# A change to a kernel

A Trainium2 kernel in raw Bass. Each change is traced through the code before it is run; then its result is given, and at the end why.

## The inputs

From the reference program:

~~~python
kernel_name = 'mk_macaron_d1_jaxref_r8_5b4eb3'
~~~

The reference program's inputs, by name, type and shape:

~~~text
L0_attn_u: float32 [8, 512, 128]
L0_attn_W_in: float32 [296, 128]
L0_attn_conv_w: float32 [160, 1, 4]
L0_attn_conv_b: float32 [160]
L0_attn_dt_bias: float32 [8]
L0_attn_A_log: float32 [8]
L0_attn_Dskip: float32 [8]
L0_attn_ln_w: float32 [256]
L0_attn_ln_b: float32 [256]
L0_attn_W_out: float32 [128, 256]
L0_ffn_router_w: float32 [128, 8]
L0_ffn_router_b: float32 [8]
L0_ffn_routed_w1: float32 [8, 128, 64]
L0_ffn_routed_w3: float32 [8, 128, 64]
L0_ffn_routed_w2: float32 [8, 64, 128]
L0_ffn_shared_w1: float32 [2, 128, 64]
L0_ffn_shared_w3: float32 [2, 128, 64]
L0_ffn_shared_w2: float32 [2, 64, 128]
~~~

## The kernel

This version passes the check below. Parts that the changes do not touch are left out, as marked.

~~~python
import concourse.bass as bass
from concourse import mybir
from contextlib import ExitStack
F32 = mybir.dt.float32
F32R = mybir.dt.float32r
BF16 = mybir.dt.bfloat16
ALU = mybir.AluOpType
ACT = mybir.ActivationFunctionType
AX = mybir.AxisListType
P = 128
B, L, D = 8, 512, 128
SEQ_TILES = L // P
TILES = B * SEQ_TILES
E, H, SHARED, TOP = 8, 64, 2, 2
PAIRS = (E + SHARED) // 2
EPS = 1e-5
HEADS, HDIM, STATE, TAPS = 8, 16, 16, 4
CHUNK = 32
BLOCKS = P // CHUNK
CHUNKS = L // CHUNK
HALF = HEADS * HDIM
HGROUPS = HEADS // BLOCKS
GATE_STEP = P // TOP
ARTANH = [1.0 / (2 * k + 1) for k in range(8)]
class Own:
    def __init__(self, engine, sem, base, most):
        self.engine, self.sem, self.base, self.most, self.n = engine, sem, base, most, 0
    def mark(self, instruction):
        self.n += 1
        instruction.then_inc(self.sem, 1)
    def ready(self):
        if self.n:
            self.engine.wait_ge(self.sem, self.base + self.n)
    def link(self, instruction):
        self.mark(instruction)
        self.ready()
    def close(self):
        assert self.n == self.most, self.n
def settle(engine, sem):
    engine.sem_inc(sem, 1)
def split_mm(pe, out, w_hi, w_lo, x_hi, x_lo, start, stop):
    pe.matmul(out, w_hi, x_hi, start=start, stop=False)
    pe.matmul(out, w_hi, x_lo, start=False, stop=False)
    return pe.matmul(out, w_lo, x_hi, start=False, stop=stop)
def run_steps(engine, step):
    step(0, 0, True, False)
    with engine.Fori(0, B // 2 - 1) as k:
        step(k * 2 + 1, 1, False, False)
        step(k * 2 + 2, 0, False, False)
    step(B - 1, 1, False, True)
class Norm:
    def __init__(self, nc, R, ctx, tag):
        def sb(name, shape):
            return [ctx.enter_context(nc.sbuf_tensor(f"{tag}_{name}{p}", shape, F32)) for p in range(2)]
        self.X, self.mhalf, self.settled = R["X"], R["mhalf"], R["settled"]
# ... lines 56 to 61 stand in the diff
        for p in range(2):
            dve.memset(self.mv[p][:, :, 2], EPS)
    def x(self, s, t):
        return self.X[:, bass.ds(s * SEQ_TILES + t, 1), :]
    def stats(self, dve, s):
        for t in range(SEQ_TILES):
            i = dve.bn_stats(self.stats_of[:, t, :], self.x(s, t))
        i.then_inc(self.own, 1)
    def moments(self, dve, s, p, tiles=range(SEQ_TILES)):
        for t in tiles:
            if t == 0:
                dve.wait_ge(self.own, s * 2 + 1)
                settle(dve, self.settled)
            i = dve.bn_aggr(self.mv[p][:, t, 0:2], self.stats_of[:, t, :])
            if t == SEQ_TILES - 1:
                i.then_inc(self.own, 1)
    def variance(self, dve, s, p):
        dve.wait_ge(self.own, s * 2 + 2)
        dve.tensor_reduce(self.ve[p][:, :], self.mv[p][:, :, 1:3], AX.X, ALU.add).then_inc(self.ve_ready, 1)
# ... lines 81 to 102 stand in the diff
    return a.rearrange("p (o e) -> p o e", o=1).to_broadcast([P, SEQ_TILES, E])
class Gates:
    OPS = 18
    def __init__(self, routing, dve, s, p, bank):
        self.r, self.dve, self.s, self.p, self.bank = routing, dve, s, p, bank
        self.own = Own(dve, routing.gate_own, s * self.OPS, self.OPS)
    def chain(self, instruction_of):
        self.own.ready()
        self.own.mark(instruction_of())
    def logits(self):
        self.dve.wait_ge(self.r.logits_ready, self.s + 1)
        v = self.bank[:, 0:SEQ_TILES * 2 * E].rearrange("p (t k e) -> p t k e", k=2, e=E)
        self.chain(lambda: self.dve.tensor_tensor(self.r.biased[:, :, :], v[:, :, 0, :], over_tiles(self.r.R["router_b"][:, :]), ALU.add))
        self.chain(lambda: self.dve.tensor_tensor(self.r.lg[0][:, :, :], v[:, :, 1, :], self.r.biased[:, :, :], ALU.add))
    def largest(self, k):
        self.chain(lambda: self.dve.tensor_reduce(self.r.top[:, k, :], self.r.lg[k][:, :, :], AX.X, ALU.max))
    def equal(self, k):
        self.chain(lambda: self.dve.tensor_tensor(self.r.eq[:, :, :], self.r.lg[k][:, :, :], over_experts(self.r.top[:, k, :]), ALU.is_equal))
    def order(self):
        self.chain(lambda: self.dve.tensor_tensor(self.r.key[:, :, :], self.r.eq[:, :, :], over_tiles(self.r.R["order"]), ALU.mult))
    def first_of(self):
        self.chain(lambda: self.dve.tensor_reduce(self.r.km[:, :], self.r.key[:, :, :], AX.X, ALU.max))
    def mark(self, k):
        self.chain(lambda: self.dve.tensor_tensor(self.r.one[:, :, k, :], self.r.key[:, :, :], over_experts(self.r.km[:, :]), ALU.is_equal))
    def remove(self):
        self.chain(lambda: self.dve.scalar_tensor_tensor(self.r.lg[1][:, :, :], self.r.one[:, :, 0, :], -3.0e38, self.r.lg[0][:, :, :],
                                                    ALU.mult, ALU.add))
    def distance(self):
        self.own.ready()
        self.dve.tensor_tensor(self.r.dm[:, :], self.r.top[:, 1, :], self.r.top[:, 0, :], ALU.subtract).then_inc(self.r.dm_ready, 1)
    def denominator(self):
        self.dve.wait_ge(self.r.ed_ready, self.s + 1)
        self.chain(lambda: self.dve.tensor_reduce(self.r.den[:, :], self.r.ed[:, :, :], AX.X, ALU.add))
    def weights(self):
        self.chain(lambda: self.dve.reciprocal(self.r.gk[:, :, 0], self.r.den[:, :]))
        self.chain(lambda: self.dve.tensor_tensor(self.r.gk[:, :, 1], self.r.ed[:, :, 0], self.r.gk[:, :, 0], ALU.mult))
    def parts(self):
        self.chain(lambda: self.dve.tensor_copy(self.r.gparts[:, :, :, 0], self.r.gk[:, :, :]))
        self.chain(lambda: self.dve.tensor_tensor(self.r.gparts[:, :, :, 1], self.r.gk[:, :, :], self.r.gparts[:, :, :, 0], ALU.subtract))
    def place(self):
        self.own.ready()
        N = SEQ_TILES * TOP
        self.dve.tensor_tensor(self.r.spots[self.p][:, :, :].rearrange("p t (k w e) -> p (t k) w e", k=TOP, e=E)[:, :, 0:2, :],
                          self.r.one[:, :, :, :].rearrange("p t k (o e) -> p (t k) o e", o=1).to_broadcast([P, N, 2, E]),
                          self.r.gparts[:, :, :, :].rearrange("p t k (w o) -> p (t k) w o", o=1).to_broadcast([P, N, 2, E]),
                          ALU.mult).then_inc(self.r.spots_ready, 1)
        self.own.close()
class Routing:
    def __init__(self, nc, R, ctx, tag, norm):
        def sb(name, shape, dt=F32):
            return ctx.enter_context(nc.sbuf_tensor(f"{tag}_{name}", shape, dt))
        self.R, self.norm = R, norm
        self.xh = [sb(f"xh{p}", [P, L], F32R) for p in range(2)]
        self.xl = [sb(f"xl{p}", [P, L], F32R) for p in range(2)]
        self.biased, self.eq = sb("biased", [P, SEQ_TILES, E]), sb("eq", [P, SEQ_TILES, E])
        self.key = sb("key", [P, SEQ_TILES, E])
        self.lg = [sb(f"lg{k}", [P, SEQ_TILES, E]) for k in range(TOP)]
        self.one = sb("one", [P, SEQ_TILES, TOP, E])
        self.top, self.km = sb("top", [P, TOP, SEQ_TILES]), sb("km", [P, SEQ_TILES])
        self.dm, self.ed, self.den = sb("dm", [P, SEQ_TILES]), sb("ed", [P, SEQ_TILES, 2]), sb("den", [P, SEQ_TILES])
        self.gk = sb("gk", [P, SEQ_TILES, TOP])
        self.gparts = sb("gparts", [P, SEQ_TILES, TOP, 2], F32R)
        self.spots = R["spots"]
# ... lines 166 to 170 left out
    def x_turn(self, pe, s, p, bank):
        pe.wait_ge(self.norm.xn_ready, s + 1)
        for t in range(SEQ_TILES):
            i = pe.transpose(bank[:, t * P:(t + 1) * P], self.norm.xn[p][:, t, :], self.R["ident"])
# ... lines 175 to 192 left out
def ffn_phase(nc, tag, R, norm, routing, next_norm, loading, weights, signals, out_dram, constant_columns=()):
    X, ident = R["X"], R["ident"]
    with ExitStack() as ctx:
        def sb(name, shape, dt=F32):
            return ctx.enter_context(nc.sbuf_tensor(f"{tag}_{name}", shape, dt))
# ... lines 198 to 240 left out
        def _(pool):
# ... lines 242 to 247 left out
            if loading:
                pool.wait_ge(loading.core_in, 16)
                norm.power(pool, 0, 0)
                loading.pool_router(pool)
                norm.power(pool, 1, 1)
                routing.softmax_power(pool, 0)
                loading.pool_down(pool)
            def step(s, p, first, last):
                if not first:
                    low_part(s - 1, 4)
                low_part(s, 0)
                if not last:
                    norm.power(pool, s + 2, p)
                low_part(s, 1)
                if last and next_norm:
                    next_norm.power(pool, 0, 0)
                low_part(s, 2)
                if not last:
                    routing.softmax_power(pool, s + 1)
                if last and next_norm:
                    next_norm.power(pool, 1, 1)
                low_part(s, 3)
            run_steps(pool, step)
        @block.scalar
        def _(act):
            def gates_out(s, p):
                act.wait_ge(gTp_ready, s + 1)
                act.activation(gT[p][:, :], PB[:, :], ACT.Copy).then_inc(gT_ready, 1)
            def silu(s, p, c):
                n, b = chunk(s, c), buf(p, c)
                act.wait_ge(up_ready, n + 1)
                act.wait_ge(prod_ready, n - 1 + CREDIT[prod_ready])
                act.activation(sil[b][:, :], PG[b][:, :], ACT.Silu).then_inc(sil_ready, 1)
            def high_part(s, c):
                hidden_written(act, s, c)
                act.wait_ge(down_done, chunk(s, c) + 1 - PAIRS + CREDIT[down_done])
                act.activation(hh[c][:, :], h[c][:, :], ACT.Copy).then_inc(hh_ready, 1)
            def out_copy(s):
                act.wait_ge(down_done, chunk(s, PAIRS) + CREDIT[down_done])
                act.wait_ge(back_ready, s + CREDIT[back_ready])
                act.activation(oT[:, :], PD[:, :], ACT.Copy).then_inc(oT_ready, 1)
            act.sem_inc(oT_ready, CREDIT[oT_ready])
            if loading:
                loading.scalar_loads(act)
                signals.start(act, signals.scalar)
                loading.scalar_router(act)
                loading.scalar_gate(act)
                routing.x_high(act, 0, 0, PT)
                loading.scalar_weights(act)
            def step(s, p, first, last):
                gates_late = first and loading
                silu(s, p, 0)
                if not last:
                    routing.x_high(act, s + 1, 1 - p, PT)
                if not first:
                    high_part(s - 1, 4)
                if not gates_late:
                    gates_out(s, p)
                silu(s, p, 1)
                if gates_late:
                    gates_out(s, p)
                high_part(s, 0)
                silu(s, p, 2)
                high_part(s, 1)
                if not first:
# ... lines 313 to 322 stand in the diff
            def product(s, p, c):
                n, b = chunk(s, c), buf(p, c)
                dve.wait_ge(sil_ready, n + 1)
                if c == 0:
                    dve.wait_ge(hl_ready, n + 1 - PAIRS + CREDIT[hl_ready])
                out = h[0] if c == 0 else pr[b]
                dve.tensor_tensor(out[:, :], sil[b][:, :], PU[b][:, :], ALU.mult).then_inc(prod_ready, 1)
            def gated(s, p, c):
                n, b = chunk(s, c), buf(p, c)
                dve.wait_ge(prod_ready, n + 1 + CREDIT[prod_ready])
                dve.wait_ge(bc_ready, s * ROUTED + c)
                dve.wait_ge(hl_ready, n + 1 - PAIRS + CREDIT[hl_ready])
                dve.tensor_tensor(h[c][:, :], pr[b][:, :], PB[:, :], ALU.mult).then_inc(h_ready, 1)
            def residual(s):
                dve.wait_ge(back_ready, s + 1 + CREDIT[back_ready])
                seq = X[:, bass.ds(s * SEQ_TILES, SEQ_TILES), :]
                dve.tensor_tensor(seq, seq, PT[:, :].rearrange("p (t d) -> p t d", d=D), ALU.add).then_inc(x_done, 1)
            for one_sem in (prod_ready, x_done):
                dve.sem_inc(one_sem, CREDIT[one_sem])
            if loading:
                dve.memset(X[:, TILES:, :], 0.0)
                for one in constant_columns:
                    one.clear(dve)
                for p in range(2):
                    dve.memset(spots[p][:, :, :], 0.0)
                weights.clear(dve)
                signals.start(dve, signals.vector)
                for s in range(2):
                    dve.wait_ge(loading.x_loaded[s], 16)
                    norm.stats(dve, s)
                    norm.moments(dve, s, s)
                    norm.variance(dve, s, s)
                    if s == 0:
                        norm.apply(dve, 0, 0)
                routing.x_low(dve, 0, 0, PT)
                loading.vector_up(dve, 0)
                loading.vector_up(dve, 1)
                dve.wait_ge(loading.core_in, 16)
                dve.wait_ge(loading.router_in, 32)
                g = Gates(routing, dve, 0, 0, PS)
                g.logits()
                g.largest(0)
                norm.apply(dve, 1, 1, [0])
                g.equal(0)
                norm.apply(dve, 1, 1, [1])
                g.order()
                norm.apply(dve, 1, 1, [2])
                g.first_of()
                norm.apply(dve, 1, 1, [3])
                g.mark(0)
                g.remove()
                g.largest(1)
                g.distance()
                g.equal(1)
                g.order()
                g.first_of()
                g.mark(1)
                g.denominator()
                g.weights()
                g.parts()
                g.place()
                dve.wait_ge(loading.x_loaded[2], 16 * (B - 2))
            else:
                g = routing.begun
                g.denominator()
                g.weights()
                g.parts()
                g.place()
            def step(s, p, first, last):
                if last:
                    ahead = next_norm is not None
                    product(s, p, 0)
                    if ahead:
                        next_norm.stats(dve, 0)
                    product(s, p, 1)
                    if ahead:
                        next_norm.moments(dve, 0, 0)
                    gated(s, p, 1)
                    if ahead:
                        next_norm.variance(dve, 0, 0)
                        next_norm.stats(dve, 1)
                    product(s, p, 2)
                    if ahead:
                        next_norm.moments(dve, 1, 1)
                    gated(s, p, 2)
                    if ahead:
                        next_norm.variance(dve, 1, 1)
                    product(s, p, 3)
                    residual(s - 1)
# ... lines 412 to 419 stand in the diff
                norm.stats(dve, s + 2)
                routing.x_low(dve, s + 1, 1 - p, PT)
                norm.moments(dve, s + 2, p)
                product(s, p, 1)
                norm.variance(dve, s + 2, p)
                gated(s, p, 1)
# ... lines 426 to 440 stand in the diff
                if not first:
                    residual(s - 1)
                g.equal(1)
                gated(s, p, 3)
                g.distance()
                g.order()
                g.first_of()
                g.mark(1)
                product(s, p, 4)
                g.denominator()
                g.weights()
                gated(s, p, 4)
                g.parts()
                g.place()
                if first and weights:
                    weights.taps(dve)
            run_steps(dve, step)
            dve.wait_ge(hh_ready, chunk(B - 1, 4) + 1)
            dve.wait_ge(hl_ready, chunk(B - 1, 4) + CREDIT[hl_ready])
            dve.tensor_tensor(hl[4][:, :], h[4][:, :], hh[4][:, :], ALU.subtract).then_inc(hl_ready, 1)
            residual(B - 1)
        @block.tensor
        def _(pe):
            def four(out, src, done):
                for t in range(SEQ_TILES):
                    i = pe.transpose(out(slice(t * P, (t + 1) * P)), src(t), ident)
                i.then_inc(done, 1)
            def gates_turn(s, p):
                pe.wait_ge(spots_ready, s + 1)
                four(lambda cols: PB[:, cols], lambda t: spots[p][:, t, :], gTp_ready)
            def up(s, p, c):
                n, b = chunk(s, c), buf(p, c)
                pe.wait_ge(prod_ready, n - 1 + CREDIT[prod_ready])
                cols = slice(c * P, (c + 1) * P)
                split_mm(pe, PG[b][:, :], R["wg_hi"][:, cols], R["wg_lo"][:, cols], xh[p][:, :], xl[p][:, :], True, True)
                split_mm(pe, PU[b][:, :], R["wu_hi"][:, cols], R["wu_lo"][:, cols], xh[p][:, :], xl[p][:, :], True, True)\
                    .then_inc(up_ready, 1)
            def gates_spread(s, p, c):
                if c == 1:
                    pe.wait_ge(gT_ready, s + 1)
                else:
                    pe.wait_ge(h_ready, s * ROUTED + c - 1)
                pe.matmul(PB[:, :], R["spread_gates"][:, (c - 1) * P:c * P], gT[p][:, :], start=True, stop=True)\
                    .then_inc(bc_ready, 1)
            def down(s, c):
                pe.wait_ge(hl_ready, chunk(s, c) + 1 + CREDIT[hl_ready])
                if c == 0:
                    pe.wait_ge(oT_ready, s + CREDIT[oT_ready])
                cols = slice(c * P, (c + 1) * P)
                split_mm(pe, PD[:, :], R["wd_hi"][:, cols], R["wd_lo"][:, cols], hh[c][:, :], hl[c][:, :],
                         c == 0, c == PAIRS - 1).then_inc(down_done, 1)
            def back(s):
                pe.wait_ge(oT_ready, s + 1 + CREDIT[oT_ready])
                four(lambda cols: PT[:, cols], lambda t: oT[:, t * P:(t + 1) * P], back_ready)
            for one_sem in (down_done, back_ready):
                pe.sem_inc(one_sem, CREDIT[one_sem])
            if loading:
                signals.start(pe, signals.tensor)
                pe.wait_ge(loading.core_in, 16)
                routing.x_turn(pe, 0, 0, PT)
                pe.wait_ge(loading.router_split, 1)
                routing.router(pe, 0, 0, PS)
                pe.wait_ge(loading.up_split, 2)
            def step(s, p, first, last):
                gates_late = first and loading
                up(s, p, 0)
                if not last:
# ... lines 508 to 524 left out
                if not last:
# ... lines 526 to 573 left out
    def sb(name, shape, dt=F32):
        return ctx.enter_context(nc.sbuf_tensor(name, shape, dt))
# ... lines 576 to 588 left out
class Loading:
# ... lines 590 to 605 left out
        for w, which, loaded in ((self.wg, "w1", self.wg_in), (self.wu, "w3", self.wu_in)):
# ... lines 607 to 627 left out
    def scalar_weights(self, act):
# ... lines 629 to 632 left out
        act.activation(self.wd_half[:, :], self.wd[:, :], ACT.Copy, scale=0.5).then_inc(self.halved, 1)
# ... lines 634 to 652 left out
class MambaWeights:
    def __init__(self, nc, R, ins, ctx):
        def sb(name, shape, dt=F32):
            R[name] = ctx.enter_context(nc.sbuf_tensor(name, shape, dt))
            return R[name]
# ... lines 658 to 726 left out
    def taps(self, engine):
        engine.wait_ge(self.rows_in, self.loads[0])
        for t in range(TAPS):
            engine.tensor_scalar(self.tx[:, t, :], self.rx[:, :], self.cw_x[:, t:t + 1], None, ALU.mult)
            i = engine.tensor_scalar(self.tbc[:, t, :], self.rbc[:, :], self.cw_bc[:, t:t + 1], None, ALU.mult)
        i.then_inc(self.taps_ready, 1)
    def vector_skip(self, dve):
        R = self.R
        dve.wait_ge(self.small, self.loads[1])
        dve.tensor_tensor(self.dcol8[:, :], self.dskip[:, :], R["head_of"], ALU.mult).then_inc(self.own_skip, 1)
# ... lines 737 to 740 left out
        dve.tensor_scalar(R["skip"][:, :], R["ident"], self.dcol[:, 0:1], None, ALU.mult)
# ... lines 742 to 756 left out
    def vector_rate(self, dve):
        dve.wait_ge(self.rate_exp, 1)
        dve.tensor_scalar(self.R["decay_rate"][:, :], self.alog[:, :], -1.0, None, ALU.mult).then_inc(self.rate_ready, 1)
# ... lines 760 to 763 left out
    def vector_out(self, dve):
# ... lines 765 to 767 left out
        for j in range(2):
            i = dve.tensor_scalar(self.wo[:, j * D:(j + 1) * D], self.wo_raw[:, j * D:(j + 1) * D], self.lnw[:, j:j + 1],
                                  None, ALU.mult)
# ... lines 771 to 826 left out
def mamba_phase(nc, R, signals, norm, next_norm, next_routing, weights):
    X, bk = R["X"], R["bank"]
    with ExitStack() as ctx:
        def sb(name, shape, dt=F32):
            return ctx.enter_context(nc.sbuf_tensor(f"m_{name}", shape, dt))
# ... lines 832 to 836 left out
        xn, xn_ready = norm.xn, norm.xn_ready
# ... lines 838 to 888 left out
        def tiles(a, n=D):
# ... lines 890 to 898 left out
        def _(pool):
# ... lines 900 to 908 left out
            def spread_decays(s):
# ... lines 910 to 914 left out
                for g, (seg, done) in enumerate(((seg0_ready, r0_ready), (seg1_ready, r1_ready))):
                    before(pool, seg, s)
                    for k in range(2):
# ... lines 918 to 920 left out
                        i = pool.tensor_tensor(Rg[g][k][:, :, :], a.to_broadcast([P, CHUNKS, CHUNK]),
                                               R["causal"].rearrange("p (o l) -> p o l", o=1)
                                               .to_broadcast([P, CHUNKS, CHUNK]), ALU.mult)
                    i.then_inc(done, 1)
            def add_bias(s):
                pool.wait_ge(xn_ready, s + 1)
# ... lines 927 to 935 left out
            def step(s, p, first, last):
# ... lines 937 to 939 left out
                if not last:
                    norm.power(pool, s + 2, p)
                else:
                    next_norm.power(pool, 0, 0)
                    next_norm.power(pool, 1, 1)
                now(pool, cb_ready, s)
                before(pool, yoff_ready, s)
                pool.tensor_tensor(tiles(Cm, P), tiles(Cc, P),
                                   R["own_chunk"][0:NC, :].rearrange("p (o l) -> p o l", o=1)
                                   .to_broadcast([NC, SEQ_TILES, P]), ALU.mult).then_inc(cm_ready, 1)
                if first:
                    states(s)
                if not last:
# ... lines 953 to 956 left out
            run_steps(pool, step)
            out_power(B - 1)
            next_routing.softmax_power(pool, 0)
        @block.scalar
        def _(act):
            def x_high(s, p):
                now(act, xT_ready, s)
                act.activation(xh[p][:, PAD:], PXT[:, :], ACT.Copy).then_inc(xh_ready, 1)
            def dt_exp(s):
                now(act, neg_ready, s)
                act.activation(u[:, :], neg[:, :], ACT.Exp).then_inc(exp_ready, 1)
            def decays(s, p):
                now(act, total_ready, s)
                act.activation(ecd[p][:, :], PS[:, SUM0:SUM0 + 2 * TH], ACT.Exp).then_inc(decay_ready, 1)
            def carries(s):
                before(act, scan_done, s)
                act.activation(carry[:, :, 1:], PS[:, 257:256 + CHUNKS].rearrange("p (o c) -> p o c", o=1)
                               .to_broadcast([P, STATE, CHUNKS - 1]), ACT.Exp).then_inc(carry_ready, 1)
            def states_copy(s):
                now(act, stt_ready, s)
                before(act, yoff_ready, s)
                act.activation(STs[:, :], PSTT[0:NC, :], ACT.Copy).then_inc(states_copied, 1)
            def y_copy(s):
                now(act, yt_ready, s)
                before(act, o_ready, s)
                act.activation(yT[:, :], PYT[:, :], ACT.Copy).then_inc(yT_ready, 1)
            def x_out(s):
                now(act, x_ready, s)
                before(act, y_ready, s)
                act.activation(xc[:, :], PX[:, :], ACT.Silu, bias=R["cb_x"][:, 0:1]).then_inc(xc_ready, 1)
            def bc_out(s):
                now(act, bc_ready, s)
                before(act, cm_ready, s)
                act.activation(Cc[:, :], PBC[0:NC, :], ACT.Silu, bias=R["cb_bc"][0:NC, 0:1])
                act.activation(Bc[:, :], PBC[NC:NC + STATE, :], ACT.Silu, bias=R["cb_bc"][NC:NC + STATE, 0:1])\
                    .then_inc(cb_ready, 1)
            x_high(0, 0)
            weights.scalar_dt(act)
            weights.scalar_conv(act)
            weights.scalar_rate(act)
            dt_exp(0)
            x_out(0)
            weights.scalar_z(act)
            x_high(1, 1)
            bc_out(0)
            def exps(s):
                for g, (seg, m, done) in enumerate(((seg0_ready, m0_ready, e0_ready), (seg1_ready, m1_ready, e1_ready))):
                    now(act, seg, s)
                    before(act, m, s)
                    act.activation(Eg[g][:, :], PSEG[g][:, :], ACT.Exp).then_inc(done, 1)
            def spread_x(s):
                now(act, xdt_ready, s)
                before(act, y_ready, s)
                for c in range(BLOCKS):
                    for b in range(BLOCKS):
                        dst, src = spread_block(c, b)
                        i = act.activation(dst, src, ACT.Copy)
                i.then_inc(xb_ready, 1)
            def step(s, p, first, last):
                if first:
                    decays(0, 0)
                    carries(0)
                    dt_exp(1)
# ... lines 1020 to 1025 stand in the diff
                states_copy(s - 1)
                if not last:
                    x_high(s + 1, 1 - p)
                exps(s)
                if not last:
                    dt_exp(s + 1)
                x_out(s)
# ... lines 1033 to 1041 stand in the diff
            def heads(a, at):
                return a[:, at:at + TH].rearrange("p (h o) -> p h o", o=1).to_broadcast([P, TH, HDIM])
            def per_head(a):
                return a[:, :].rearrange("p (h o) -> p h o", o=HDIM)
            def x_low(s, p):
                now(dve, xh_ready, s)
                dve.tensor_tensor(xl[p][:, PAD:], PXT[:, :], xh[p][:, PAD:], ALU.subtract).then_inc(xl_ready, 1)
            class TimeSteps:
                def __init__(self, s, p):
                    self.s, self.p = s, p
                    self.own = Own(dve, own_time, s * TIME_OPS, TIME_OPS)
                def th(self, a):
                    return a[:, 0:TH].rearrange("p (t h) -> p t h", h=HEADS)
                def part(self, k):
                    return PS[:, 0:2 * TH].rearrange("p (t k h) -> p t k h", k=2, h=HEADS)[:, :, k, :]
                def row(self, a):
                    return a[:, :].rearrange("p (o h) -> p o h", o=1).to_broadcast([P, SEQ_TILES, HEADS])
                def biased(self):
                    now(dve, dt_ready, self.s)
                    return dve.tensor_tensor(self.th(v), self.part(1), self.row(R["dt_bias"]), ALU.add)
                def raw(self):
                    return dve.tensor_tensor(self.th(raw), self.part(0), self.th(v), ALU.add)
                def negative(self):
                    return dve.scalar_tensor_tensor(neg[:, :], raw[:, :], -1.0, raw[:, :], ALU.mult, ALU.min)\
                        .then_inc(neg_ready, 1)
                def positive(self):
                    dve.tensor_scalar(pos[:, :], raw[:, :], 0.0, None, ALU.max)
                def plus_two(self):
                    now(dve, exp_ready, self.s)
                    return dve.tensor_scalar(v[:, :], u[:, :], 2.0, None, ALU.add)
                def inverse(self):
                    return dve.reciprocal(w[:, :], v[:, :])
                def ratio(self):
                    return dve.tensor_tensor(v[:, :], u[:, :], w[:, :], ALU.mult)
                def square(self):
                    return dve.tensor_tensor(w[:, :], v[:, :], v[:, :], ALU.mult)
                def term(self, k):
                    if k == len(ARTANH) - 1:
                        return dve.tensor_scalar(q[:, :], w[:, :], ARTANH[k], None, ALU.mult)
                    return dve.scalar_tensor_tensor(q[:, :], q[:, :], ARTANH[k], w[:, :] if k else v[:, :], ALU.add, ALU.mult)
                def softplus(self):
                    return dve.scalar_tensor_tensor(dt[self.p][:, :], q[:, :], 2.0, pos[:, :], ALU.mult, ALU.add)
                def decay(self):
                    dve.tensor_tensor(self.th(at), self.th(dt[self.p]), self.row(R["decay_rate"]), ALU.mult)\
                        .then_inc(at_ready, 1)
            def block_decays(s):
                now(dve, cum_ready, s)
                dve.tensor_tensor(amask[:, :].rearrange("p (c b) -> p c b", b=BLOCKS),
                                  PS[:, 128:256].rearrange("p (c b) -> p c b", b=BLOCKS),
                                  R["own_block"].rearrange("p (o b) -> p o b", o=1)
                                  .to_broadcast([P, CHUNKS * HGROUPS, BLOCKS]), ALU.mult).then_inc(own_decay, 1)
                dve.tensor_tensor(totX[:, :].rearrange("p (t c) -> p t c", c=BLOCKS),
                                  PS[0:TH, 272:272 + BLOCKS].rearrange("p (o c) -> p o c", o=1)
                                  .to_broadcast([TH, SEQ_TILES, BLOCKS]),
                                  R["own_tile"][0:TH, :].rearrange("p (t c) -> p t c", c=BLOCKS), ALU.mult)\
                    .then_inc(totx_ready, 1)
                dve.wait_ge(own_decay, s + 1)
                before(dve, r1_ready, s)
                dve.tensor_reduce(aB[:, :], amask[:, :].rearrange("p (c b) -> p c b", b=BLOCKS), AX.X, ALU.add)\
                    .then_inc(ab_ready, 1)
            def states_part(s, p):
                now(dve, yoff_ready, s)
                dve.tensor_tensor(per_head(yo), per_head(PYO), heads(ecd[p], 0), ALU.mult).then_inc(yo_ready, 1)
            def y_sum(s):
# ... lines 1106 to 1126 left out
            def z_stats(s):
                now(dve, z_ready, s)
                for t in range(SEQ_TILES):
                    i = dve.bn_stats(stats2[:, t, 1, :], PZ[t // 2][:, (t % 2) * 2 * D:(t % 2) * 2 * D + HALF])
                i.then_inc(zstats_done, 1)
            def decayed(s, g, e, done):
                now(dve, e, s)
                dve.tensor_tensor(Mg[g][:, :, :, :].rearrange("p c t l -> p (c t l)"), Eg[g][:, :], PGR[:, :],
                                  ALU.mult).then_inc(done, 1)
            def residual(s):
# ... lines 1137 to 1139 left out
                for t in range(SEQ_TILES):
                    seq = X[:, bass.ds(s * SEQ_TILES + t, 1), :].rearrange("p o d -> p (o d)")
                    at_col = (t % 2) * 2 * D + HALF
                    i = dve.scalar_tensor_tensor(seq, PZ[t // 2][:, at_col:at_col + D], rstd2[:, t:t + 1], seq,
                                                 ALU.mult, ALU.add)
# ... lines 1145 to 1160 left out
                link(line())
            for k in range(len(ARTANH) - 1, -1, -1):
                link(g.term(k))
            link(g.softplus())
            g.decay()
            g.own.close()
            weights.vector_centre(dve)
            block_decays(0)
            weights.vector_z(dve)
            def xdt_product(s, p):
                now(dve, xt_ready, s)
                before(dve, xb_ready, s)
                dve.tensor_tensor(per_head(xdt), per_head(PXCT), heads(dt[p], 0), ALU.mult).then_inc(xdt_ready, 1)
            def xdec_product(s, p):
                now(dve, xdt_ready, s)
                now(dve, decay_ready, s)
                before(dve, st_ready, s)
                dve.tensor_tensor(per_head(xdec), per_head(xdt), heads(ecd[p], TH), ALU.mult).then_inc(xdec_ready, 1)
            def b_of_chunks(s):
                now(dve, bt_ready, s)
                dve.tensor_tensor(Bm[:, :, :, :],
                                  PBT[:, BT0:BT0 + SEQ_TILES * STATE].rearrange("p (t o n) -> p t o n", t=SEQ_TILES, o=1)
                                  .to_broadcast([P, SEQ_TILES, BLOCKS, STATE]),
                                  R["own_block"].rearrange("p (a c o) -> p a c o", a=1, o=1)
                                  .to_broadcast([P, SEQ_TILES, BLOCKS, STATE]), ALU.mult).then_inc(bm_ready, 1)
            def g_masked(s):
                now(dve, g_ready, s)
                before(dve, g_spread, s)
                dve.tensor_tensor(Gm[:, :, :], tiles(PG, P),
                                  R["causal_block"].rearrange("p (o l) -> p o l", o=1).to_broadcast([P, SEQ_TILES, P]),
                                  ALU.mult).then_inc(gm_ready, 1)
            def scan(s):
                now(dve, st_ready, s)
                now(dve, carry_ready, s)
                before(dve, state_ready, s)
                dve.tensor_tensor_scan(after_chunk[:, :, :].rearrange("p n c -> p (n c)"),
                                       carry[:, :, :].rearrange("p n c -> p (n c)"), PST[:, 0:STATE * CHUNKS],
                                       0.0, ALU.mult, ALU.add).then_inc(scan_done, 1)
            def step(s, p, first, last):
                back = not first
                ahead = not last
                def apart(i, work, *args):
                    g.own.mark(i)
                    if work in (y_stats, y_moments, y_variance):
                        if back:
                            work(s - 1, *args)
                    elif work:
                        work(dve, s + 2, p, *args)
                    g.own.ready()
                def time_lines():
                    apart(g.plus_two(), norm.moments, [0])
                    apart(g.inverse(), norm.moments, [1])
                    apart(g.ratio(), y_moments, 0)
                    apart(g.square(), y_moments, 1)
                    apart(g.term(7), y_moments, 2)
                    apart(g.term(6), y_moments, 3)
                    apart(g.term(5), norm.moments, [2])
                    apart(g.term(4), y_variance)
                    apart(g.term(3), norm.moments, [3])
                    apart(g.term(2), None)
                    apart(g.term(1), norm.variance)
                    apart(g.term(0), None)
                    apart(g.softplus(), None)
# ... lines 1224 to 1240 stand in the diff
                    xdt_product(0, 0)
                    b_of_chunks(0)
                    g_masked(0)
                    g = TimeSteps(1, 1)
                    g.own.link(g.biased())
                    g.own.link(g.raw())
                    g.negative()
                    g.positive()
                    xdec_product(0, 0)
                    time_lines()
                    finish()
                    return
                if ahead:
                    x_low(s + 1, 1 - p)
                    norm.stats(dve, s + 2)
                if back:
                    states_part(s - 1, 1 - p)
                    y_sum(s - 1)
                if ahead:
                    g = TimeSteps(s + 1, 1 - p)
                    apart(g.biased(), y_stats, 0)
                    apart(g.raw(), y_stats, 1)
                    g.negative()
                    g.positive()
                    if back:
                        y_stats(s - 1, 2)
                        y_stats(s - 1, 3)
                    time_lines()
                else:
                    for t in range(SEQ_TILES):
                        y_stats(s - 1, t)
                    next_norm.stats(dve, 0)
                    for t in range(SEQ_TILES):
                        y_moments(s - 1, t)
                    next_norm.moments(dve, 0, 0)
                    y_variance(s - 1)
                    next_norm.variance(dve, 0, 0)
                    next_norm.stats(dve, 1)
                    next_norm.moments(dve, 1, 1)
                    next_norm.variance(dve, 1, 1)
                if back:
                    residual(s - 1)
                xdt_product(s, p)
                if ahead:
                    block_decays(s + 1)
                xdec_product(s, p)
                b_of_chunks(s)
                g_masked(s)
                finish()
            run_steps(dve, step)
            last = B - 1
            next_routing.x_low(dve, 0, 0, NEXT_XT)
            states_part(last, 1)
            y_sum(last)
            g = Gates(next_routing, dve, 0, 0, NEXT_LOGITS)
            g.logits()
            y_stats(last, 0)
            y_stats(last, 1)
            g.largest(0)
            y_stats(last, 2)
            g.equal(0)
            y_stats(last, 3)
            g.order()
            y_moments(last, 0)
            g.first_of()
            y_moments(last, 1)
            g.mark(0)
            y_moments(last, 2)
            g.remove()
            y_moments(last, 3)
            g.largest(1)
            y_variance(last)
# ... lines 1313 to 1317 left out
            residual(last)
            next_routing.begun = g
        @block.tensor
        def _(pe):
# ... lines 1322 to 1325 left out
            def x_turn(s, p):
                pe.wait_ge(xn_ready, s + 1)
                four(lambda t: PXT[:, tile(t)], lambda t: xn[p][:, t, :], R["ident"], xT_ready)
# ... lines 1329 to 1453 left out
            def step(s, p, first, last):
# ... lines 1455 to 1470 left out
                if not last:
# ... lines 1472 to 1475 left out
                if not last:
# ... lines 1477 to 1486 left out
                if not last:
# ... lines 1488 to 1490 left out
                if not last:
# ... lines 1492 to 1502 left out
def program(nc, ins, out):
    with ExitStack() as ctx:
# ... lines 1505 to 1508 left out
        routings = [Routing(nc, R, ctx, tag, norm) for tag, norm in (("ffn1", norms[0]), ("ffn2", norms[2]))]
# ... lines 1510 to 1525 left out
~~~

## The check

Each version is built for the chip and then run in the instruction-level simulator with its race detector on. The run must end, and the outputs must be finite and agree with the reference within bounds. A version can fail by a data race, a semaphore race, a deadlock, NaN or inf, wrong values, a read of memory that it has not written, or a refusal by the build. The simulator fills memory that was never written with NaN and refuses most reads of bytes that still belong to an earlier tile.

## Change 1, to the kernel above

~~~diff
--- before.py
+++ after.py
@@ -56,6 +56,7 @@
         self.stats_of = ctx.enter_context(nc.sbuf_tensor(f"{tag}_stats", [P, SEQ_TILES, 6], F32))
         self.mv, self.ve, self.rstd, self.xn = (sb("mv", [P, SEQ_TILES, 3]), sb("ve", [P, SEQ_TILES]),
                                                 sb("rstd", [P, SEQ_TILES]), sb("xn", [P, SEQ_TILES, D]))
+        self.nmean, self.shift = sb("nmean", [P, SEQ_TILES]), sb("shift", [P, SEQ_TILES])
         self.own, self.ve_ready, self.rstd_ready, self.xn_ready = (
             ctx.enter_context(nc.semaphore(f"{tag}_{n}")) for n in ("norm_own", "ve_ready", "rstd_ready", "xn_ready"))
     def clear(self, dve):
@@ -81,22 +82,25 @@
     def power(self, pool, s, p):
         pool.wait_ge(self.ve_ready, s + 1)
         pool.tensor_tensor(self.rstd[p][:, :], self.ve[p][:, :], self.mhalf, ALU.pow).then_inc(self.rstd_ready, 1)
+        pool.tensor_scalar(self.nmean[p][:, :], self.mv[p][:, :, 0], -1.0, None, ALU.mult).then_inc(self.rstd_ready, 1)
+        pool.wait_ge(self.rstd_ready, s * 3 + 2)
+        pool.tensor_tensor(self.shift[p][:, :], self.nmean[p][:, :], self.rstd[p][:, :], ALU.mult).then_inc(self.rstd_ready, 1)
     def apply(self, dve, s, p, tiles=range(SEQ_TILES)):
         for t in tiles:
             if t == 0:
-                dve.wait_ge(self.rstd_ready, s + 1)
+                dve.wait_ge(self.rstd_ready, s * 3 + 1)
             i = dve.tensor_scalar(self.xn[p][:, t:t + 1, :], self.x(s, t), self.mv[p][:, t, 0:1],
                                   self.rstd[p][:, t:t + 1], ALU.subtract, ALU.mult)
             if t == SEQ_TILES - 1:
                 i.then_inc(self.xn_ready, 1)
-    def first_moments(self, dve):
-        for s in range(2):
-            self.stats(dve, s)
-            self.moments(dve, s, s)
-            self.variance(dve, s, s)
-    def first_apply(self, dve):
-        for s in range(2):
-            self.apply(dve, s, s)
+    def scaled(self, act, s, p, tiles=range(SEQ_TILES)):
+        for t in tiles:
+            if t == 0:
+                act.wait_ge(self.rstd_ready, s * 3 + 3)
+            i = act.activation(self.xn[p][:, t:t + 1, :], self.x(s, t), ACT.Identity, bias=self.shift[p][:, t:t + 1],
+                               scale=self.rstd[p][:, t:t + 1])
+            if t == SEQ_TILES - 1:
+                i.then_inc(self.xn_ready, 1)
 def over_experts(a):
     return a.rearrange("p (t o) -> p t o", o=1).to_broadcast([P, SEQ_TILES, E])
 def over_tiles(a):
@@ -313,10 +317,18 @@
                     out_copy(s - 1)
                 silu(s, p, 3)
                 high_part(s, 2)
+                if not last:
+                    norm.scaled(act, s + 2, p, [0, 1])
+                elif next_norm:
+                    next_norm.scaled(act, 0, 0)
                 silu(s, p, 4)
                 high_part(s, 3)
+                if not last:
+                    norm.scaled(act, s + 2, p, [2, 3])
             run_steps(act, step)
             high_part(B - 1, 4)
+            if next_norm:
+                next_norm.scaled(act, 1, 1)
             out_copy(B - 1)
         @block.vector
         def _(dve):
@@ -412,8 +424,6 @@
                     gated(s, p, 3)
                     product(s, p, 4)
                     gated(s, p, 4)
-                    if ahead:
-                        next_norm.first_apply(dve)
                     return
                 g = Gates(routing, dve, s + 1, 1 - p, PS)
                 product(s, p, 0)
@@ -426,15 +436,11 @@
                 g.logits()
                 product(s, p, 2)
                 g.largest(0)
-                norm.apply(dve, s + 2, p, [0])
                 g.equal(0)
-                norm.apply(dve, s + 2, p, [1])
                 g.order()
                 gated(s, p, 2)
                 g.first_of()
-                norm.apply(dve, s + 2, p, [2])
                 g.mark(0)
-                norm.apply(dve, s + 2, p, [3])
                 g.remove()
                 product(s, p, 3)
                 g.largest(1)
@@ -1020,6 +1026,7 @@
                     act.wait_ge(xb_cleared, 1)
                     spread_x(0)
                     exps(0)
+                    norm.scaled(act, 2, 0)
                     return
                 decays(s, p)
                 carries(s)
@@ -1033,9 +1040,14 @@
                 y_copy(s - 1)
                 bc_out(s)
                 spread_x(s)
+                if not last:
+                    norm.scaled(act, s + 2, p)
+                else:
+                    next_norm.scaled(act, 0, 0)
             run_steps(act, step)
             states_copy(B - 1)
             next_routing.x_high(act, 0, 0, NEXT_XT)
+            next_norm.scaled(act, 1, 1)
             y_copy(B - 1)
         @block.vector
         def _(dve):
@@ -1224,17 +1236,13 @@
                     g.decay()
                     g.own.close()
                 def finish():
+                    z_stats(s)
                     now(dve, g_spread, s)
                     decayed(s, 0, e0_ready, m0_ready)
                     scan(s)
                     decayed(s, 1, e1_ready, m1_ready)
                     if first:
                         block_decays(1)
-                    z_stats(s)
-                    if ahead:
-                        norm.apply(dve, s + 2, p)
-                    else:
-                        next_norm.first_apply(dve)
                 if first:
                     x_low(1, 1)
                     norm.stats(dve, 2)
~~~

### Trace

1. Hunks in order.
 - `Norm.__init__`: adds `nmean` and `shift`, two `[P, 4]` F32 buffers each per norm.
 - `power` (Pool): three increments of `rstd_ready` per sequence instead of one, plus one self-wait. `apply` waits for `s*3+1`. `scaled` is a new ACT form of apply that waits for `s*3+3`. `first_moments` and `first_apply` are removed.
 - FFN scalar: `scaled(s+2)` in halves around `silu(s,p,4)`. On the last step `next_norm.scaled(0,0)`, and after the loop `scaled(1,1)`.
 - FFN vector: the applies go from the steps, and the prologue applies for sequences 0 and 1 stay.
 - Mamba scalar: `scaled(2,0)` in the first step, `scaled(s+2,p)` at each later step's end, `next_norm.scaled` for 0 and 1.
 - Mamba vector: applies removed, `z_stats(s)` moved to the head of `finish`.

2. Counts on `rstd_ready`. For s=0 Pool posts 1 (rstd), 2 (nmean), 3 (shift). The self-wait is `0*3+2 = 2`, so both inputs of shift are complete. For s=1 it posts 4, 5, 6 with self-wait 5. For s=6 the values are 19, 20, 21. `apply(0)` waits for 1 and `apply(1)` for 4, and those values are the rstd increments. All increments come from Pool, whose queue is FIFO. The Trainium skill's GPSIMD page warns that Pool cores are not synchronised between neighbours. Here every instruction reads and writes the same partitions, and shift has a real wait. Nothing is left open.

3. Arithmetic: `nmean = -mean`, `shift = -mean*rstd`, and ACT computes `rstd*x + shift`. That is `(x-mean)*rstd` up to rounding. `mv[:, :, 0]` is the mean and column 1 the variance, since the reduce takes `1:3` with EPS at 2. The ScalarE page says scale and bias may be per-partition `[128,1]` operands. Output and input are `[P,1,D]` F32 in SBUF, and bias and scale are F32 `[P,1]`. The Pool operands are SBUF only. All are legal.

4. Does `s+2` run past X? The loop gives k=0..2, so s=1..6, and s=6 asks for sequence 8, tiles 32 to 35. `dve.memset(X[:, TILES:, :], 0.0)` shows extra tiles, and `norm.stats(dve, s + 2)` already reads them at s=6. Mean 0 and variance 0 give a finite rstd through EPS. `scaled(8)` reads the same range as the removed apply.

5. Is `mv[p]` overwritten while Pool's new nmean still reads it? `moments(s+2,p)` runs in step s on VectorE after `x_low(s+1)`. That depends on xh of s+1, on PE's `x_turn(s+1)`, and on `xn_ready >= s+2`. For s+1 >= 2 that increment is ACT's, behind `rstd_ready >= (s+1)*3+3`, well past nmean(s). At the start, FFN `apply(1)` waits for 4, which covers nmean(0) before `moments(2,0)`. For nmean(1) against `moments(3,1)` in step 1, x_low(2) rests on ACT's wait for 9, which covers 5. In Mamba, `moments(2,0)` follows `x_low(1,1)`, behind xn(1), behind 6.

6. `ve[p]`, `rstd[p]` and `shift[p]` reuse: `power(s+2,p)` waits for `ve_ready >= s+3`, posted by a variance after x_low(s+1). That implies xn(s+1), and ACT issues scaled(s) before scaled(s+1) in its strict FIFO. So the old rstd and shift reads are finished. At the FFN start, apply(0) and apply(1) precede variance(2) on VectorE itself. The removed `rstd_ready` waits on VectorE are therefore replaced by this chain.

7. `xn[p]` reuse: `scaled(s+2,p)` overwrites what PE transposed for s. Earlier in the same ACT step, `x_high(s+1)` waits for the PE transposes of s+1, which come after those of s. In Mamba's first step, `x_high(1,1)` in the prologue does this for xn[0]. For the final FFN and Mamba steps the destination belongs to `next_norm`, a separate buffer.

8. `xn_ready` in FFN1 now has two incrementers: VectorE for 1 and 2, ACT from 3. Could ACT's come first? ACT waits for 9 on `rstd_ready`, which needs variance(2), issued after apply(1) on VectorE. The order is fixed.

9. X on ACT: reads of sequence s+2 follow its load or residual through stats, variance and power. The residual for that sequence depends on its own xn. Mamba's Pool `add_bias` waits for `xn_ready >= s+1`, now ACT's increment after its last read. Its body is left out, but the wait covers any write of that sequence.

10. FFN cycles. ACT's scaled(s+2) stands after `high_part(s,2)`. Pool's power(s+2) needs only low_part(s,0) ahead of it and variance after `product(s,p,1)`, all fed by earlier silu and high_part calls. On the last step `next_norm.power(0,0)` follows low_part(s,1). `scaled(1,1)` stands after `high_part(B-1,4)`; power(1,1) follows low_part(s,2). `out_copy(B-1)` comes later and nothing needed for scaled(1,1) depends on it. ACT's x_high(s+1) in step s needs xn from step s-1, already issued.

11. Mamba cycles. `scaled(2,0)` needs variance(2) in `time_lines`, which needs dt_exp(1), issued earlier on ACT. Pool's power(2) stands before the cm product, whose inputs do not depend on scaled(2). Later steps are alike: `scaled(s+2)` is last, and its next user is x_high(s+2) in step s+1. At the end, x_high(0,0,NEXT_XT) needs next xn 1, issued in the last step; scaled(1,1) needs 6, posted by Pool before `out_power(B-1)`.

12. `z_stats(s)` before `now(dve, g_spread, s)`. It writes `stats2[:, t, 1, :]`; y_moments(s-1) was issued earlier on the same engine, and y_variance(s-1), also ahead of `finish`, waits for it. No printed ACT instruction reads PZ, and residual(s-1) has already read it on VectorE. The hazard is a cycle: if PE makes z(s) only after something awaiting m0 or m1 of s, VectorE stops. PE's step is left out, so its order cannot be settled; z itself needs the split x of s and free PZ banks, both supplied before `finish`. No printed line makes it depend on decayed.

13. Space: each norm gains 4 × 16 = 64 bytes per partition, small even if padded. `first_apply`'s printed callers are all removed, and `first_moments` has no printed caller.

14. Weighing: no certain fault appears. The riskiest new access is Pool's read of `mv[p]` against the next bn_aggr, closed by `act.wait_ge(self.rstd_ready, s * 3 + 3)` feeding xn and x_low. The unclosed residue is PE's order of z against the masked products. The forecast is that the version passes.

Verdict before the run: it passes the check (chance of passing: 82 in 100).

### Result

The version passed the check. It also gave the right result on a Trainium2 chip.

## Why change 1 passed

A near version failed with a data race:

~~~text
RaceCondition: Single-core race (core 0)
READ(ffn1_nmean0) without proper synchronization with prior op WRITE(ffn1_nmean0) which is Pool instruction #7, but this READ is only synchronized with Pool instructions through #6.
Prior Instruction I-106 :  PL TensorScalarPtr out=[dt.float32@ffn1_nmean0_set:[[4, 128], [1, 4]]] in=[dt.float32@ffn1_mv0_set:[[12, 128], [3, 4]], -1] op0=AluOpType.mult reverse0=False op1=AluOpType.bypass reverse1=False apply_transpose=False is_tensor_scalar_addr=False is_scalar_tensor_tensor=False is_tensor_tensor_scan=False negate_second_output=False 
[cut]
~~~

From that version to this one:

~~~diff
--- before.py
+++ after.py
@@ -83,11 +83,11 @@
         pool.wait_ge(self.ve_ready, s + 1)
         pool.tensor_tensor(self.rstd[p][:, :], self.ve[p][:, :], self.mhalf, ALU.pow).then_inc(self.rstd_ready, 1)
-        pool.tensor_scalar(self.nmean[p][:, :], self.mv[p][:, :, 0], -1.0, None, ALU.mult)
-        pool.wait_ge(self.rstd_ready, s * 2 + 1)
+        pool.tensor_scalar(self.nmean[p][:, :], self.mv[p][:, :, 0], -1.0, None, ALU.mult).then_inc(self.rstd_ready, 1)
+        pool.wait_ge(self.rstd_ready, s * 3 + 2)
         pool.tensor_tensor(self.shift[p][:, :], self.nmean[p][:, :], self.rstd[p][:, :], ALU.mult).then_inc(self.rstd_ready, 1)
     def apply(self, dve, s, p, tiles=range(SEQ_TILES)):
         for t in tiles:
             if t == 0:
-                dve.wait_ge(self.rstd_ready, s * 2 + 1)
+                dve.wait_ge(self.rstd_ready, s * 3 + 1)
             i = dve.tensor_scalar(self.xn[p][:, t:t + 1, :], self.x(s, t), self.mv[p][:, t, 0:1],
                                   self.rstd[p][:, t:t + 1], ALU.subtract, ALU.mult)
@@ -97,5 +97,5 @@
         for t in tiles:
             if t == 0:
-                act.wait_ge(self.rstd_ready, s * 2 + 2)
+                act.wait_ge(self.rstd_ready, s * 3 + 3)
             i = act.activation(self.xn[p][:, t:t + 1, :], self.x(s, t), ACT.Identity, bias=self.shift[p][:, t:t + 1],
                                scale=self.rstd[p][:, t:t + 1])
~~~

The easiest break was inside `power`. On Pool, `shift` is made from `nmean` and `rstd`, both written just before it. The increment on the `nmean` instruction and `pool.wait_ge(self.rstd_ready, s * 3 + 2)` close it. For s=0 the wait asks for 2, and only the `rstd` and `nmean` completions can supply 2. For s=6 it asks for 20, after 19 and 20.

In the near version `nmean` had no increment and the wait was `s * 2 + 1`, so for s=0 it asked for 1 and covered only `rstd`. The message fits: the write of `ffn1_nmean0` is Pool instruction #7, and the read is synchronized only through #6. Likely #6 is the `rstd` instruction and the reader is the `shift` one; the cut message does not print the reader.

The deciding rule comes from the message: program order on Pool alone does not count as synchronization. The GPSIMD page's warning is about partitions that a different core wrote. These operands appear to share one start partition, so harm on a chip from the near version is not established, and no chip run of it is shown.

The consumers follow the new count: `apply` waits for `s * 3 + 1`, `scaled` for `s * 3 + 3`.

The trace in hindsight. The forecast was right. Step 2 decided it: it counted 1, 2, 3 and matched the self-wait of 2 to both inputs of `shift`. Step 14 named another access, the read of `mv[p]`, as riskiest; the near run failed on `nmean`.

Step 10 is false where it says "needs only low_part(s,0) ahead of it": `low_part(s - 1, 4)` also stands ahead on Pool when not first. ACT issues `high_part(s - 1, 4)` before `scaled`, so the order still closes.

Steps 5, 6, 7 and 9 rest partly on left-out waits or bodies (`x_low`, PE transposes, `add_bias`). Step 12 guessed what z needs on PE. The pass settles the doubt about a cycle from the moved `z_stats`.

To carry over. When a change adds a Pool instruction whose result the next Pool instruction reads, check that a wait or an explicit drain stands between them; if it is a wait on the producer's own increment, as here, check that the wait's count includes it, then recount every other wait on that semaphore.
